# A change to a kernel

A Trainium2 kernel in Tile. Each change is traced through the code before it is run; then its result is given, and at the end why.

## The kernel

This version passes the check below. Parts that the changes do not touch are left out, as marked.

~~~python
import math
from contextlib import ExitStack
import concourse.bass as bass
import concourse.tile as tile
from concourse import mybir
from concourse.masks import make_identity
from concourse._compat import with_exitstack
F32 = mybir.dt.float32
F32R = mybir.dt.float32r
BF16 = mybir.dt.bfloat16
I32 = mybir.dt.int32
U32 = mybir.dt.uint32
AF = mybir.ActivationFunctionType
ALU = mybir.AluOpType
AX = mybir.AxisListType
ET = mybir.EngineType
PSUM = bass.MemoryType.PSUM
DRAM = bass.MemoryType.DRAM
P = 128
D = 256
KC = D // P
H = 8
C = D // H
NE = 8
EPS = 1e-5
NEG = -1.0e30
FAR = float(1 << 20)
# ... lines 28 to 34 stand in the diff
    return bass.AP(tensor=ap.tensor, offset=ap.offset, ap=[[0, P], [1, n]])
def view(ap, offset, dims):
    return bass.AP(tensor=ap.tensor, offset=ap.offset + offset, ap=dims)
def rev(ap):
    (ps, pn), (fs, fn) = [list(d) for d in ap.ap]
    return bass.AP(tensor=ap.tensor, offset=ap.offset + fs * (fn - 1), ap=[[ps, pn], [-fs, fn]])
@with_exitstack
def gps_kernel(ctx: ExitStack, tc: tile.TileContext, a: dict, out: bass.AP, dbg=None):
# ... lines 43 to 45 left out
    E = a["src"].shape[0]
    NT = -(-N // P)
    NP = NT * P
    LAST = N - (NT - 1) * P
    EP = max(d for d in range(1, P + 1) if E % d == 0)
    EC = E // EP
    EPAD = -(-E // (8 * UB)) * 8 * UB
    EROW = EPAD // P
    NU = -(-E // UB) + NT - 1
# ... lines 55 to 65 stand in the diff
    quads = [range(t, min(t + 4, NT)) for t in range(0, NT, 4)]
    const = ctx.enter_context(tc.tile_pool(name="const", bufs=1))
    dram = ctx.enter_context(tc.tile_pool(name="dram", bufs=1, space=DRAM))
    ident = const.tile([P, P], F32, name="ident")
    make_identity(nc, ident)
    iota2 = const.tile([P, 2 * P], F32, name="iota2")
    iota = iota2[:, :P]
    iota2b = const.tile([P, 2 * P], BF16, name="iota2b")
    iota_b = iota2b[:, :P]
    pcol = const.tile([P, 1], F32, name="pcol")
    with tc.tile_pool(name="ints", bufs=1) as ints:
        iota_i = ints.tile([P, 2 * P], I32, name="iota_i")
        nc.gpsimd.iota(iota_i, pattern=[[1, 2 * P]], base=0, channel_multiplier=0)
# ... lines 79 to 81 left out
        nc.gpsimd.iota(pcol_i, pattern=[[1, 1]], base=0, channel_multiplier=1)
        nc.vector.tensor_copy(pcol, pcol_i)
    ones = const.tile([P, P], F32, name="ones")
    nc.vector.memset(ones, 1.0)
    upper = const.tile([P, P], F32, name="upper")
    nc.vector.tensor_scalar(upper, iota, pcol, None, op0=ALU.is_gt)
    upper_eq = const.tile([P, P], F32, name="upper_eq")
    nc.vector.tensor_scalar(upper_eq, iota, pcol, None, op0=ALU.is_ge)
    valid = const.tile([P, 1], F32, name="valid")
    nc.vector.tensor_scalar(valid, pcol, float(LAST), None, op0=ALU.is_lt)
    blockmask = const.tile([P, P], F32, name="blockmask")
    nc.vector.memset(blockmask, 0.0)
    for h in range(P // C):
        s = slice(h * C, (h + 1) * C)
        nc.vector.memset(blockmask[s, s], 1.0 / N)
# ... lines 97 to 103 stand in the diff
    start_b = const.tile([P, NT + 1], F32, name="start_b")
    ed = {k: dram.tile([EROW, P], t, name=f"ed_{k}") for k, t in (("src", I32), ("dst", I32), ("w", F32))}
    xl_tab = dram.tile([NP, XW], F32, name="xl_tab")
# ... lines 107 to 117 stand in the diff
            )
            tc.keep_in_program_order(w)
            yield
    clear = clear_edges()
    def some(gen, n):
        for _ in range(n):
            next(gen, None)
# ... lines 125 to 134 left out
    def layer_norm(pool, xs, outs, factors=None):
# ... lines 136 to 142 left out
        for i, xt in enumerate(xs):
            st = pool.tile([P, 6], F32, tag="ln_st", name="ln_st")
# ... lines 145 to 153 left out
    def transpose_in(psum, src, dst, tag="tp"):
# ... lines 155 to 187 left out
    def mm(ps, pairs, pin=False):
        for i, (l, r) in enumerate(pairs):
            w = nc.tensor.matmul(ps, lhsT=l, rhs=r, start=i == 0, stop=i == len(pairs) - 1)
            if pin and i == 0:
                tc.keep_in_program_order(w)
# ... lines 193 to 204 left out
        EW = EPAD // P
# ... lines 206 to 213 left out
        gt = pool.tile([P, EW], F32, name="oo_gt")
        cnt = pool.tile([P, 1], F32, name="oo_cnt")
        nc.vector.tensor_tensor(gt, f[:, :EW], f[:, 1:], op=ALU.is_gt)
        nc.vector.tensor_reduce(cnt, gt, axis=AX.X, op=ALU.add)
        ps = psum.tile([1, 1], F32, name="oo_ps")
        nc.tensor.matmul(ps, lhsT=cnt, rhs=ones[:, 0:1], start=True, stop=True)
# ... lines 220 to 229 left out
        ps = psum.tile([P, 2, P], F32, tag="cs_ps", name="cs_ps")
        nc.tensor.matmul(ps[:EP, 0, :nd], lhsT=upper[:EP, :EP], rhs=cnt, start=True, stop=True)
        nc.tensor.matmul(ps[:EP, 1, :nd], lhsT=ones[:EP, :EP], rhs=cnt, start=True, stop=True)
        tot = pool.tile([EP, nd], F32, tag="cs_tot", name="cs_tot")
        nc.vector.tensor_copy(tot, ps[:EP, 1, :nd])
        base = pool.tile([EP, nd], F32, tag="cs_base", name="cs_base")
# ... lines 236 to 260 left out
        key = pool.tile([EP, EC], F32, name="cs_key")
# ... lines 262 to 281 left out
        EW = EPAD // P
# ... lines 283 to 287 left out
        nc.vector.tensor_scalar(dg, ident, r, None, op0=ALU.mult)
        ps = psum.tile([P, P], F32, tag="bs", name="bs_ps")
        nc.tensor.matmul(ps, lhsT=ones, rhs=dg, start=True, stop=True)
# ... lines 291 to 294 left out
        nc.vector.tensor_scalar(lt, ps, thr, None, op0=ALU.is_lt, op1=ALU.add, accum_out=k)
# ... lines 296 to 298 left out
        row = pool.tile([NB1, EW], I32, name="bs_row")
# ... lines 300 to 305 left out
        st = pool.tile([NB1, 1], F32, name="bs_st")
# ... lines 307 to 309 left out
        ps = psum.tile([P, P], F32, tag="bs", name="bs_ps2")
        nc.tensor.matmul(ps[:, :NB1], lhsT=ones[:NB1, :], rhs=dg[:NB1, :NB1], start=True, stop=True)
        nc.vector.tensor_copy(start, ps[:, :NB1])
    def unit_rows(pool, psum, start, B, n, keys):
        lg = B.bit_length() - 1
        ng = -(-n // P)
        T = lambda nm, sh, dt=F32: pool.tile(sh, dt, name=f"u{B}_{nm}")
        si = T("si", [P, NT + 1], I32)
# ... lines 318 to 339 left out
        nc.gpsimd.iota(uc_i, pattern=[[P, ng]], base=0, channel_multiplier=1)
# ... lines 341 to 348 left out
        nc.vector.tensor_reduce(b, m, axis=AX.X, op=ALU.add)
        nc.vector.tensor_mul(m, m, dv.unsqueeze(1).to_broadcast([P, ng, NT]))
        t = T("t", [P, ng])
        nc.vector.tensor_reduce(t, m, axis=AX.X, op=ALU.add)
# ... lines 353 to 372 left out
            ps = psum.tile([P, P], F32, tag="bs", name="u_ps")
# ... lines 374 to 376 left out
    def local_dst(pool, b, d, B, name, dt):
        ng = b.shape[1]
        b128 = pool.tile([P, ng], F32, name=name + "_b")
        nc.vector.tensor_scalar_mul(b128, b, float(P))
        df = pool.tile([P, ng, B], F32, name=name + "_f")
        dl = pool.tile([P, ng, B], dt, name=name)
# ... lines 383 to 388 left out
    def to_columns(psum, rows_, B, dst, eng):
        ng = rows_.shape[1]
        J = B // P
        for i in range(ng):
            ps = psum.tile([P, J, P], F32, tag="cols", name="ps_cols")
            for j in range(J):
                nc.tensor.transpose(ps[:, j, :], rows_[:, i, j * P : (j + 1) * P], ident)
            o = dst[:, i * J * P : (i + 1) * J * P].rearrange("p (u j) -> p j u", j=J)
            eng(o, ps)
    def gcn_blocks(pool, psum, e_src, e_dl, blk_b, over):
        ng = -(-NGB // P)
# ... lines 400 to 406 stand in the diff
        to_columns(psum, got["src"][1], P, e_src, nc.vector.tensor_copy)
        di, df = got["dst"]
# ... lines 409 to 416 stand in the diff
        nc.vector.scalar_tensor_tensor(
# ... lines 418 to 459 stand in the diff
            tc.keep_in_program_order(w)
            yield
            tc.keep_in_program_order(nc.vector.tensor_add(e_n, e_n, eq[:, k : k + EW]))
# ... lines 463 to 485 stand in the diff
    NTILE = NGP * UB
    e_src = gp.tile([P, NTILE], I32, name="e_src")
# ... lines 488 to 493 stand in the diff
    dl_d = dram.tile([NGP * P, UB], BF16, name="dl_d")
    dst_d = dram.tile([NGP * P + 1, UB], F32, name="dst_d")
    NTP = -(-NG * GT // P)
    fl_d = dram.tile([NTP * P * H, 4 * P], BF16, name="fl_d")
    thr_d = dram.tile([2 * (GT + 1), P], F32, name="thr_d")
    row_d = dram.tile([NG, 2 * H * (GT + 1)], F32, name="row_d")
    one_d = dram.tile([NG, 2 * P], F32, name="one_d")
    def log_weights(pool, w, lw, B):
        ng = w.shape[1]
# ... lines 503 to 511 left out
    def gat_units(pool, psum, start):
# ... lines 513 to 525 left out
        nc.vector.tensor_scalar(unit_o, o, float(NT), None, op0=ALU.add)
        yield
        sf = pool.tile([P, NGP, UB], F32, name="gu_sf")
        nc.vector.tensor_copy(sf, got["src"])
        to_columns(psum, sf, UB, e_src, nc.vector.tensor_copy)
        yield
        df, dl = local_dst(pool, b, got["dst"], UB, "gu_dl", F32)
# ... lines 533 to 541 left out
        ends = pool.tile([1, 2], F32, name="gu_ends")
# ... lines 543 to 572 left out
        ps = psum.tile([P, P], F32, tag="bs", name="ps_thr")
# ... lines 574 to 597 left out
        sf = pool.tile([P, got["src"].shape[1], P], F32, name="cu_sf")
        nc.vector.tensor_copy(sf, got["src"])
        to_columns(psum, sf, P, e_src, nc.vector.tensor_copy)
        _, dl = local_dst(pool, b, got["dst"], P, "cu_dl", F32)
        to_columns(psum, dl, P, e_dl, nc.scalar.copy)
    with tc.tile_pool(name="ep", bufs=1) as ep, tc.tile_pool(name="eps", bufs=1, space=PSUM) as eps:
# ... lines 604 to 609 left out
        with tc.If(unsorted > 0):
            with tc.tile_pool(name="cs", bufs=1) as cs, tc.tile_pool(
# ... lines 612 to 614 left out
    with tc.tile_pool(name="p0", bufs=1) as p0, tc.tile_pool(name="p0w", bufs=2) as p0w, tc.tile_pool(
        name="ps0g", bufs=1, space=PSUM
    ) as ps0g:
        log_exp_tables()
        g_ps = [ps0g.tile([P, D + 1], F32, name=f"g_ps{c}") for c in range(KC)]
        with tc.tile_pool(name="ps0", bufs=2, space=PSUM) as ps0:
# ... lines 621 to 684 left out
            with tc.tile_pool(name="eq", bufs=1) as eq, tc.tile_pool(
                name="eqs", bufs=1, space=PSUM
# ... lines 687 to 699 stand in the diff
                    pass
        ga = [p0.tile([P, D + 1], F32, name=f"ga{c}") for c in range(KC)]
# ... lines 702 to 704 left out
        with tc.tile_pool(name="ps0b", bufs=2, space=PSUM) as psb:
# ... lines 706 to 713 left out
            def with_bias(w, b, name):
                t = load_w(p0, a[w], name)
                row = p0.tile([1, D], F32, name=name + "_b")
# ... lines 717 to 749 left out
            for i in range(KC):
                ps = psb.tile([P, D], F32, tag="b", name="ps_m0")
                mm(ps, [(wq[:, c, i * P : (i + 1) * P], a0[c]) for c in range(KC)])
                nc.vector.tensor_copy(m0[:, i, :], ps)
            ps = psb.tile([P, D], F32, tag="b", name="ps_c0")
            mm(ps[0:1, :], [(bq[:, c : c + 1], a0[c]) for c in range(KC)])
            nc.vector.tensor_add(bias0, bias0, ps[0:1, :])
    sums_scope = ExitStack()
# ... lines 758 to 764 stand in the diff
    QT = GT // 4
    att8 = gp.tile([P, KC, QT, 4 * H], F32, name="att8")
    nc.vector.memset(att8, 0.0)
    for h in range(H):
        r = slice(h * C % P, h * C % P + C)
# ... lines 770 to 779 left out
    def reg(row, u, eng, top):
        return nc.values_load(
            row[0:1, u : u + 1], engines=[eng], min_val=0, max_val=top,
            skip_runtime_bounds_check_because="from counts of at most all buckets",
        )
    GH = GT // 2
    with tc.tile_pool(name="gatg", bufs=3) as gg, tc.tile_pool(name="gatw", bufs=2) as gw, tc.tile_pool(
        name="psg", bufs=2, space=PSUM
    ) as psg:
        st = {}
# ... lines 790 to 845 left out
        def softmax(g):
# ... lines 847 to 865 left out
            nc.tensor.matmul(
                aT, lhsT=al.rearrange("p t h -> p (t h)"), rhs=ident, is_transpose=True,
                start=False, stop=True, skip_group_check=True,
            )
            fw = gw.tile([P, P], F32, tag="fw", name="fw")
            nc.vector.tensor_tensor_scan(fw, fl[:, 0, :], aT, NEG, op0=ALU.add, op1=ALU.max)
            bw = gw.tile([P, P], F32, tag="bw", name="bw")
            nc.vector.tensor_tensor_scan(rev(bw), rev(fl[:, 1, :]), rev(fw), NEG, op0=ALU.add, op1=ALU.max)
# ... lines 874 to 880 stand in the diff
            nc.vector.tensor_copy(cx[:, 0, :, 1:], rp[:, 0, :].rearrange("o (t h) -> o h t", h=H))
            nc.vector.tensor_copy(cx[:, 1, :, :GT], rp[:, 1, :].rearrange("o (t h) -> o h t", h=H))
            cy = gw.tile([1, 2, H, GT + 1], F32, tag="cy", name="cy", bufs=3)
            s["carry"] = cy
            fy = [cy[:, k, :, :].rearrange("o h t -> o (h t)") for k in range(2)]
            fx = [cx[:, k, :, :].rearrange("o h t -> o (h t)") for k in range(2)]
# ... lines 887 to 890 left out
            dm = gw.tile([1, H], F32, tag="dm", name="dm")
            nc.vector.tensor_sub(dm, cy[:, 0, :, 0], cy[:, 1, :, 0])
# ... lines 893 to 899 stand in the diff
                )
            cl = psg.tile([P, 2], F32, tag="sm", name="cl")
            for k in range(2):
                nc.tensor.transpose(cl[:, k : k + 1], ct[:, k, :], ident[0:1, 0:1])
            cc = gw.tile([P, 2], F32, tag="cc", name="cc")
# ... lines 905 to 916 left out
            sc = psg.tile([P, H + 1], F32, tag="agg", name="sc")
# ... lines 918 to 925 left out
        def sums(u, acc):
            s, i = st[u // GU], u % GU
            if i % 2 == 0:
# ... lines 929 to 936 left out
                nc.vector.tensor_mul(xh, xh, xq[:, :, D : D + H].unsqueeze(3).to_broadcast([P, 4, H, C]))
            ps = psg.tile([P, XW], F32, tag="agg", name="ps_agg")
            mm(ps, [(s["oh"][:, i % 2 * 2 + j, :], tile_of(s, 2 * i + j)) for j in range(2)])
            new = gw.tile([P, XW], F32, tag="acc", name="acc", bufs=3)
            nc.vector.scalar_tensor_tensor(new, acc, keep[:, u : u + 1], ps, op0=ALU.mult, op1=ALU.add)
            o = reg(unit_o, u, ET.Activation, NT)
# ... lines 943 to 949 stand in the diff
                some(clear, it % 3 != 1)
            if 1 <= it <= NG:
# ... lines 952 to 970 left out
    BK = 256
    REG0 = NP + BK
    NBK = (2 * N + NE * (BK - 1)) // BK
    XI = D + 2
# ... lines 975 to 985 left out
    def places(psum, hot, n):
        ct = psum.tile([P, 8, NE], F32, tag="ct", name="ct")
# ... lines 988 to 991 left out
        for i in range(n):
            nc.tensor.matmul(
                ct[:, i + 1 :, :], lhsT=ones, rhs=hot[:, i : i + 1, :].to_broadcast([P, 7 - i, NE]),
                start=False, stop=i == n - 1,
            )
        return ct
    nodes = ExitStack()
    xp = nodes.enter_context(tc.tile_pool(name="xp", bufs=1))
    X = xp.tile([P, NT, D], F32, name="X")
# ... lines 1001 to 1009 stand in the diff
    deg = xp.tile([P, NT], F32, name="deg")
    nc.vector.tensor_scalar(oob, valid, -FAR, FAR, op0=ALU.mult, op1=ALU.add)
    io8 = iota[:, :NE]
    m0_scope = ExitStack()
    m0p = m0_scope.enter_context(tc.tile_pool(name="m0", bufs=1))
# ... lines 1015 to 1018 left out
    none = m0p.tile([P, BK // P, XI], F32, name="none")
    def scatter_edges():
        for c in range(EW):
# ... lines 1022 to 1033 left out
            yield
    scatter = scatter_edges()
    anchor = []
    with tc.tile_pool(name="m0g", bufs=2) as mg, tc.tile_pool(
        name="m0s", bufs=2, space=PSUM
# ... lines 1039 to 1045 stand in the diff
        nc.sync.dma_start(buf0[NE * REG0 :, :].rearrange("(j p) f -> p j f", p=P), none)
        wg = load_w(mg, a["Wg"], "wg")
        bg = load_bc(mg, a["bg"], "bg")
        off0 = mg.tile([P, NE], F32, name="off0", bufs=1)
        nc.vector.tensor_scalar(off0, io8, float(REG0), -1.0, op0=ALU.mult, op1=ALU.add)
        tok_i = mg.tile([P, NT], I32, name="tok_i", bufs=1)
        nc.gpsimd.iota(tok_i, pattern=[[P, NT]], base=0, channel_multiplier=1)
        nc.vector.tensor_copy(tok, tok_i)
        cnt = mg.tile([P, NE], F32, name="cnt", bufs=1)
        for grp in tb_groups:
# ... lines 1056 to 1109 left out
            ct = places(ms1, mf, n)
# ... lines 1111 to 1144 left out
        nc.gpsimd.iota(kio_i, pattern=[[1, NBK]], base=0, channel_multiplier=0)
# ... lines 1146 to 1152 left out
        nc.vector.tensor_reduce(ecol, ge, axis=AX.X, op=ALU.add)
        nc.vector.tensor_mul(ge, ge, nb.unsqueeze(1).to_broadcast([P, NBK, NE]))
        before = mg.tile([P, NBK], F32, name="before", bufs=1)
        nc.vector.tensor_reduce(before, ge, axis=AX.X, op=ALU.add)
# ... lines 1157 to 1161 left out
        nc.vector.scalar_tensor_tensor(before, ecol, float(REG0), before, op0=ALU.mult, op1=ALU.add)
# ... lines 1163 to 1176 left out
    with tc.tile_pool(name="m0b", bufs=2) as mb, tc.tile_pool(name="m0p", bufs=2, space=PSUM) as mp:
        def expert_in(k):
            r = nc.values_load(
                blk_r[0:1, k : k + 1], engines=[ET.SP], min_val=0, max_val=NE * REG0,
                skip_runtime_bounds_check_because="a block of an expert's region, or of no tokens",
            )
            e = nc.values_load(
                blk_e[0:1, k : k + 1], engines=[ET.SP], min_val=0, max_val=NE - 1,
                skip_runtime_bounds_check_because="cut to the experts",
# ... lines 1186 to 1188 left out
            w1 = mb.tile([P, KC, F0], F32, tag="w1", name="w1")
# ... lines 1190 to 1225 left out
        def expert_out(s, k):
            xb = s["xb"]
            id_ = mb.tile([P, 2], F32, tag="id", name="id_")
# ... lines 1229 to 1233 left out
            for j in range(2):
# ... lines 1235 to 1241 left out
                w = nc.gpsimd.indirect_dma_start(
                    out=y_d, out_offset=bass.IndirectOffsetOnAxis(ap=id_i[:, j : j + 1], axis=0),
                    in_=y, in_offset=None, bounds_check=2 * NP - 1, oob_is_err=False,
                )
                tc.declare_no_dep(w.ins, group="y0", reason="each choice has a row of its own")
                tc.add_to_no_dep_group("y0", w.ins)
                anchor.append(w.ins)
# ... lines 1249 to 1254 stand in the diff
                expert_hidden(ex[k])
            if k + 1 < NBK:
                ex[k + 1] = expert_in(k + 1)
            some(scatter, 4 if k < NBK - 8 else 2)
# ... lines 1259 to 1261 left out
        nc.vector.tensor_scalar(dinv, deg, 1.0, None, op0=ALU.add)
        rsqrt(mb, dinv, "dinv_")
    m0_scope.close()
    F1 = a["gcn_W1"].shape[1]
    tabs = [dram.tile([NP, 3 * F1], BF16, name=f"gcn_tab{i}") for i in range(2)]
    with tc.tile_pool(name="p4", bufs=1) as p4:
# ... lines 1268 to 1283 left out
        w1 = load_w(p4, a["mix_w1"], "mw1")
# ... lines 1285 to 1287 left out
        b2 = load_bc(p4, a["mix_b2"], "mb2")
        wg5 = load_w(p4, a["gate_w"], "wg5")
# ... lines 1290 to 1295 stand in the diff
        sq = p4.tile([P, NT], F32, name="sq")
        nc.vector.reciprocal(sq, dinv)
        def start_sums():
            nc.vector.tensor_mul(
                gacc[:, :NT, :], gb1.unsqueeze(1).to_broadcast([P, NT, F1]), sq.unsqueeze(2).to_broadcast([P, NT, F1])
            )
        start_sums()
        def split3(pool, ts, v):
            n = v.shape[1]
            r = pool.tile([P, 7, F1], F32, tag="s3", name="s3", bufs=1)[:, :n, :]
            part = [h3[:, ts, k * F1 : (k + 1) * F1] for k in range(3)]
            nc.scalar.copy(part[0], v)
            nc.vector.tensor_sub(r, v, part[0])
            nc.vector.tensor_copy(part[1], r)
            nc.vector.tensor_sub(r, r, part[1])
# ... lines 1311 to 1316 stand in the diff
                xg = X[:, t0 : t0 + n, :]
                for k in range(2):
                    y = p4a.tile([P, 7, D], F32, tag="y", name="y4")
                    load_tiles(y, y_d[k * NP : k * NP + N, :], grp, nc.sync)
# ... lines 1321 to 1349 left out
        psk_scope = ExitStack()
        p4w = psk_scope.enter_context(tc.tile_pool(name="p4w", bufs=2))
        psc = psk_scope.enter_context(tc.tile_pool(name="psc", bufs=2, space=PSUM))
        with tc.tile_pool(name="mw", bufs=2) as mw, tc.tile_pool(name="msk", bufs=1, space=PSUM) as msk, tc.tile_pool(
# ... lines 1354 to 1368 left out
                    ps = mps.tile([P, 2 * D], F32, tag="mm", name="ps_kv")
# ... lines 1370 to 1422 left out
                ps = mps.tile([P, 2 * D], F32, tag="mm", name="ps_sv")
# ... lines 1424 to 1433 left out
                ps = mps.tile([P, 2 * D], F32, tag="mm", name="ps_r")
# ... lines 1435 to 1438 left out
                ps = mps.tile([P, 2 * D], F32, tag="mm", name="ps_bq")
# ... lines 1440 to 1445 left out
                ps = mps.tile([P, 2 * D], F32, tag="mm", name="ps_m1")
                mm(ps[:, :D], [(kvs[c][:, cs], w1[:, c, :]) for c in range(KC)])
                nc.vector.tensor_add(m1[:, i, :], ps[:, :D], w1[:, i, :])
                ps = mps.tile([P, 2 * D], F32, tag="mm", name="ps_c1")
                mm(ps[:, :1], [(w1[:, c, cs], bkq[:, c : c + 1]) for c in range(KC)])
                nc.vector.tensor_add(c1[:, i : i + 1], ps[:, :1], b1[:, i : i + 1])
        with tc.tile_pool(name="mg", bufs=2) as mw, tc.tile_pool(name="mgs", bufs=2, space=PSUM) as mps:
# ... lines 1453 to 1456 left out
                    ps = mps.tile([P, 2 * P], F32, tag="mm", name="ps_g")
# ... lines 1458 to 1469 left out
        def gathered(i):
            for u in range(NGB):
                b = nc.values_load(
                    blk_b1[0:1, u : u + 1], engines=[ET.DVE], min_val=0, max_val=NT - 1,
                    skip_runtime_bounds_check_because="a bucket of destinations",
# ... lines 1475 to 1480 left out
                oh = p4w.tile([P, 2 * P], BF16, tag="oh1", name="oh1")
                w = nc.vector.tensor_scalar(oh, iota2b, e_dl1[:, u : u + 1], None, op0=ALU.is_equal)
                tc.keep_in_program_order(w)
                ps = psc.tile([P, 2, F1], F32, tag="agg", name="ps_conv")
                for k in range(2):
                    mm(ps[:, k, :], [(oh[:, k * P : (k + 1) * P], hj[:, q, :]) for q in range(3)], pin=True)
# ... lines 1487 to 1498 stand in the diff
                    nc.sync.dma_start(m[:, :n, :], edges_of(d, s0, n))
                    for j in range(n):
                        w = nc.tensor.matmul(
                            ps.rearrange("p k f -> p (k f)"), lhsT=m[:, j, :], rhs=h3[:, s0 + j, :],
                            start=s0 + j == 0, stop=s0 + j == NT - 1,
# ... lines 1504 to 1513 stand in the diff
        for grp in tb_groups:
            t0, n = grp[0], len(grp)
            t1 = t0 + n
            ts = slice(t0, t1)
            hs = p4w.tile([P, 7, F1], F32, tag="hs2", name="hs2", bufs=1)[:, :n, :]
            nc.vector.scalar_tensor_tensor(
                hs, gacc[:, ts, :], 0.0, dinv2[:, ts].unsqueeze(2).to_broadcast([P, n, F1]), op0=ALU.max, op1=ALU.mult,
# ... lines 1521 to 1526 left out
        with tc.tile_pool(name="bd", bufs=1) as bd, tc.tile_pool(name="bds", bufs=1, space=PSUM) as bds:
            tot = bd.tile([P, 1], F32, name="bd_tot")
# ... lines 1529 to 1536 left out
        with tc.If(bad > 0):
# ... lines 1538 to 1545 left out
            with tc.tile_pool(name="gu", bufs=1) as gu, tc.tile_pool(name="guw", bufs=2) as guw, tc.tile_pool(
                name="gus", bufs=1, space=PSUM
            ) as gus, tc.tile_pool(name="guc", bufs=2, space=PSUM) as guc:
# ... lines 1549 to 1552 left out
                def convolve_all(i):
                    for u in range(NU1):
                        b = nc.values_load(
                            u_b[0:1, u : u + 1], engines=[ET.DVE], min_val=0, max_val=NT - 1,
                            skip_runtime_bounds_check_because="from counts of at most all buckets",
# ... lines 1558 to 1565 left out
                        ps = guc.tile([P, F1], F32, tag="agg", name="ps_u")
                        mm(ps, [(oh, hj[:, q, :]) for q in range(3)])
                        acc_b = gacc[:, bass.ds(b, 1), :].rearrange("p o f -> p (o f)")
# ... lines 1569 to 1585 left out
        with tc.tile_pool(name="g5", bufs=2) as g5, tc.tile_pool(name="g5s", bufs=2, space=PSUM) as s5, tc.tile_pool(
# ... lines 1587 to 1615 left out
                        pt = s5.tile([F1, P], F32, tag="at", name="ps_at")
# ... lines 1617 to 1660 left out
                pos = g5.tile([P, 7], F32, tag="pos", name="pos")
# ... lines 1662 to 1683 left out
    with tc.tile_pool(name="p5", bufs=2) as p5, tc.tile_pool(name="ps5", bufs=2, space=PSUM) as ps5:
# ... lines 1685 to 1758 left out
        for k, (e, r0, n) in enumerate(steps):
# ... lines 1760 to 1765 left out
    with tc.tile_pool(name="fx", bufs=2) as fx, tc.tile_pool(name="fxs", bufs=1, space=PSUM) as fxs:
        tot = fx.tile([P, 1], F32, name="fx_tot")
        nc.vector.tensor_reduce(tot, odd, axis=AX.X, op=ALU.add)
        ps = fxs.tile([1, 1], F32, name="fx_ps")
        nc.tensor.matmul(ps, lhsT=tot, rhs=ones[:, 0:1], start=True, stop=True)
        nc.vector.tensor_copy(nodd, ps)
        some = nc.values_load(
            nodd[0:1, 0:1], min_val=0, max_val=NE * CP * D, skip_runtime_bounds_check_because="a count"
        )
# ... lines 1775 to 1808 left out
    cols = lambda b: b.reshape(-1, P).T
# ... lines 1810 to 1849 left out
~~~

## The check

Each version is built for the chip and then run in the instruction-level simulator with its race detector on. The run must end, and the outputs must be finite and agree with the reference within bounds. A version can fail by a data race, a semaphore race, a deadlock, NaN or inf, wrong values, a read of memory that it has not written, or a refusal by the build. The simulator fills memory that was never written with NaN and refuses most reads of bytes that still belong to an earlier tile. Tile gives a tile its slot at its first write; tiles of one tag take their slots in the order in which the code first writes them, while other ready work may be reordered; a deadlock over slots is found when the kernel is built. The race detector takes semaphore waits and drains, with what follows from them, as order. Queue order serves between TensorE's matmuls and transposes, except in the row-tile case below; on another engine it does not order a compute instruction's write after an earlier compute instruction's read, whatever the distance. It also counts as data races, when nothing orders them, two engines on one PSUM bank and 32-partition quadrant, reads included; two matmuls from different row tiles of one tiling mode into one bank and quadrant; and two Pool instructions in which different Q7 cores both read or both write the same 16 partitions, the cores being counted from each operand's start partition. A wait on an engine's compute instruction covers its earlier compute instructions. Most reads of SBUF or PSUM bytes last written under another tensor's name are refused, padding included.

## Change 1, to the kernel above

~~~diff
--- before.py
+++ after.py
@@ -28,7 +28,8 @@
 UB = 256
 GU = 8
 GT = GU * UB // P
-KD = 56
+LK = 6
+KD = 1 << LK
 SB = 64
 XW = D + H + 1
 def bcast(ap, n):
@@ -55,11 +56,12 @@
     NG = -(-NU // GU)
     NU = NG * GU
     NU1 = -(-E // P) + NT - 1
-    NGB = min(200, E // P)
-    EG = NGB * P
-    EW = -(-(E - EG) // P)
-    ANS = NT << 20
-    assert NT <= SB and EG + P * EW + KD <= EPAD
+    NGB = min(176, E // P)
+    EW = -(-E // P) - NGB
+    EM = P * EW
+    NV = min(32, NT)
+    ANS = NV << 20
+    assert NT <= SB and EW + NGB <= EROW and EW >= KD
     def rows(t):
         return LAST if t == NT - 1 else P
     tb_groups = [range(t, min(t + 7, NT)) for t in range(0, NT, 7)]
@@ -97,7 +99,8 @@
     zacc = const.tile([P, XW], F32, name="zacc")
     nc.vector.memset(zacc, 0.0)
     dinv = const.tile([P, NT], F32, name="dinv")
-    over = const.tile([P, 2], F32, name="over")
+    over = const.tile([P, 3], F32, name="over")
+    n_rows = const.tile([P, 1], F32, name="n_rows")
     row_i = const.tile([P, NT], I32, name="row_i")
     m0 = const.tile([P, KC, D], F32, name="m0")
     bias0 = const.tile([1, D], F32, name="bias0")
@@ -107,11 +110,13 @@
     xr_tab = dram.tile([NP, 2 * D], F32, name="xr_tab")
     xnT_d = dram.tile([NT, P, KC * P], F32, name="xnT_d")
     edges_d = dram.tile([ANS, 1], BF16, name="edges_d")
+    key_d = dram.tile([KD + EM + KD, 1], F32, name="key_d")
+    row0_d = dram.tile([NP + P + 1, 1], F32, name="row0_d")
     def edges_of(d, s0, n):
         return view(edges_d, (d << 20) + s0 * P, [[SB * P, P], [P, n], [1, P]])
     def clear_edges():
         z = 448
-        for d in range(NT):
+        for d in range(NV):
             w = nc.sync.dma_start(
                 view(edges_d, d << 20, [[SB * P, P], [z, NT * P // z], [1, z]]),
                 zacc.bitcast(BF16)[:, :z].unsqueeze(1).to_broadcast([P, NT * P // z, z]),
@@ -400,7 +405,11 @@
         got = {}
         for k in ("src", "dst"):
             i = pool.tile([P, ng, P], I32, name=f"gb_{k}")
-            nc.sync.dma_start(i, ed[k][: ng * P, :].rearrange("(g p) e -> p g e", p=P))
+            if ng * P > NGB:
+                nc.vector.memset(i[:, ng - 1, :], 0 if k == "src" else int(FAR))
+            for g in range(ng):
+                n = min(P, NGB - g * P)
+                nc.sync.dma_start(i[:n, g, :], ed[k][EW + g * P : EW + g * P + n, :])
             f = pool.tile([P, ng, P], F32, name=f"gb_{k}f")
             nc.vector.tensor_copy(f, i)
             got[k] = (i, f)
@@ -409,8 +418,8 @@
         nc.vector.tensor_single_scalar(di[:, :, 0], di[:, :, 0], 7, op=ALU.logical_shift_right)
         b = pool.tile([P, ng], F32, name="gb_b")
         nc.vector.tensor_copy(b, di[:, :, 0])
-        bi = pool.tile([1, ng * P], I32, name="gb_bi")
-        nc.sync.dma_start(bi, view(ed["dst"], 0, [[1, 1], [P, ng * P]]))
+        bi = pool.tile([1, NGB], I32, name="gb_bi")
+        nc.sync.dma_start(bi, view(ed["dst"], EM, [[1, 1], [P, NGB]]))
         nc.vector.tensor_single_scalar(bi, bi, 7, op=ALU.logical_shift_right)
         nc.vector.tensor_copy(blk_b, bi)
         dl = pool.tile([P, ng, P], F32, name="gb_dl")
@@ -418,42 +427,79 @@
             dl, b.unsqueeze(2).to_broadcast([P, ng, P]), -float(P), df, op0=ALU.mult, op1=ALU.add
         )
         to_columns(psum, dl, P, e_dl, nc.scalar.copy)
-        gt = pool.tile([P, ng, P], F32, name="gb_gt")
-        nc.vector.tensor_scalar(gt, dl, float(2 * P), None, op0=ALU.is_ge)
-        if ng * P > NGB:
-            live = pool.tile([P, 1], F32, name="gb_live")
-            nc.vector.tensor_scalar(live, pcol, float(NGB - (ng - 1) * P), None, op0=ALU.is_lt)
-            nc.vector.tensor_scalar(gt[:, ng - 1, :], gt[:, ng - 1, :], live, None, op0=ALU.mult)
-        nc.vector.tensor_reduce(over, gt.rearrange("p g e -> p (g e)"), axis=AX.X, op=ALU.add)
-    mid = slice(KD, KD + EW)
-    def edge_keys(pool, key):
-        L = EW + 2 * KD
-        di = pool.tile([P, L], I32, name="ek_di")
-        nc.sync.dma_start(di, view(ed["dst"], EG - KD, [[EW, P], [1, L]]))
-        si = pool.tile([P, L], I32, name="ek_si")
-        nc.sync.dma_start(si, view(ed["src"], EG - KD, [[EW, P], [1, L]]))
-        df = pool.tile([P, L], F32, name="ek_df")
-        nc.vector.tensor_copy(df, di)
-        nc.vector.tensor_copy(key, si)
+        nc.vector.tensor_scalar(dl, dl, float(2 * P), None, op0=ALU.is_ge)
+        nc.vector.scalar_tensor_tensor(df, df, FAR, dl, op0=ALU.is_lt, op1=ALU.mult)
+        nc.vector.tensor_reduce(over, df.rearrange("p g e -> p (g e)"), axis=AX.X, op=ALU.add)
+    def edge_rows(pool, psum, key, e_at):
+        di = pool.tile([P, EW], I32, name="er_di")
+        nc.sync.dma_start(di, view(ed["dst"], 0, [[EW, P], [1, EW]]))
+        si = pool.tile([P, EW], I32, name="er_si")
+        nc.sync.dma_start(si, view(ed["src"], 0, [[EW, P], [1, EW]]))
+        pl = pool.tile([P, 1], I32, name="er_pl")
+        nc.vector.memset(pl, -1)
+        nc.sync.dma_start(pl[1:], view(ed["dst"], EW - 1, [[EW, P - 1], [1, 1]]))
+        df = pool.tile([P, EW + 1], F32, name="er_df")
+        nc.vector.tensor_copy(df[:, 1:], di)
+        nc.vector.tensor_copy(df[:, :1], pl)
+        t = pool.tile([P, EW], I32, name="er_t")
+        nc.gpsimd.iota(t, pattern=[[1, EW]], base=0, channel_multiplier=EW)
         yield
-        seg = pool.tile([P, L], F32, name="ek_seg")
-        nc.vector.memset(seg[:, 0:1], 0.0)
-        nc.vector.tensor_tensor(seg[:, 1:], df[:, 1:], df[:, : L - 1], op=ALU.not_equal)
-        nc.vector.tensor_tensor_scan(
-            seg, ones[:, 0:1].to_broadcast([P, L]), seg, 0.0, op0=ALU.mult, op1=ALU.add
-        )
-        nc.vector.scalar_tensor_tensor(key, seg, 8192.0, key, op0=ALU.mult, op1=ALU.add)
-        nc.vector.memset(key[0:1, :KD], -1.0)
+        pos = pool.tile([P, EW], F32, name="er_pos")
+        nc.vector.tensor_copy(pos, t)
+        st = pool.tile([P, EW], F32, name="er_st")
+        nc.vector.tensor_tensor(st, df[:, 1:], df[:, :EW], op=ALU.not_equal)
+        nc.vector.tensor_mul(st, st, pos)
+        w1 = ones[:, 0:1].to_broadcast([P, EW])
+        nc.vector.tensor_tensor_scan(st, w1, st, 0.0, op0=ALU.mult, op1=ALU.max)
+        ps = psum.tile([P, P], F32, tag="bs", name="er_ps")
+        nc.tensor.transpose(ps[0:1, :], st[:, EW - 1 :], ident)
+        row = pool.tile([1, P + 1], F32, name="er_row")
+        nc.vector.memset(row[:, 0:1], 0.0)
+        nc.vector.tensor_tensor_scan(row[:, 1:], ones[0:1, :], ps[0:1, :], 0.0, op0=ALU.mult, op1=ALU.max)
+        ps = psum.tile([P, P], F32, tag="bs", name="er_ps2")
+        nc.tensor.transpose(ps[:, 0:1], row[:, :P], ident[0:1, 0:1])
+        first = pool.tile([P, 1], F32, name="er_first")
+        nc.vector.tensor_copy(first, ps[:, 0:1])
+        nc.vector.tensor_scalar(st, st, first, None, op0=ALU.max)
         yield
-        many = pool.tile([P, EW], F32, name="ek_many")
-        nc.vector.tensor_tensor(many, seg[:, mid], seg[:, 2 * KD :], op=ALU.is_equal)
-        nc.vector.scalar_tensor_tensor(many, df[:, mid], FAR, many, op0=ALU.is_lt, op1=ALU.mult)
-        nc.vector.tensor_reduce(over[:, 0:1], many, axis=AX.X, op=ALU.add)
+        nc.vector.tensor_sub(t, pos, st)
+        nc.vector.tensor_single_scalar(t, t, KD - 1, op=ALU.bitwise_and)
+        nc.vector.tensor_scalar(st, t, 0.0, None, op0=ALU.is_equal)
+        nc.vector.tensor_tensor_scan(pos, w1, st, 0.0, op0=ALU.mult, op1=ALU.add)
+        tot = pool.tile([P, 1], F32, name="er_tot")
+        nc.vector.tensor_copy(tot, pos[:, EW - 1 :])
+        ps = psum.tile([P, P], F32, tag="bs", name="er_ps3")
+        nc.tensor.matmul(ps[:, 0:1], lhsT=upper, rhs=tot, start=True, stop=True)
+        nc.tensor.matmul(ps[:, 1:2], lhsT=ones, rhs=tot, start=True, stop=True)
+        nc.vector.tensor_copy(n_rows, ps[:, 1:2])
+        nc.vector.tensor_scalar(first, ps[:, 0:1], -1.0, None, op0=ALU.add)
+        vi = di
+        nc.vector.tensor_scalar(vi, pos, first, None, op0=ALU.add)
+        yield
+        nc.vector.tensor_scalar(st, vi, float(NV * P), None, op0=ALU.is_ge)
+        nc.vector.tensor_reduce(over[:, 0:1], st, axis=AX.X, op=ALU.add)
+        nc.vector.tensor_scalar(t, vi, 1023, 13, op0=ALU.bitwise_and, op1=ALU.logical_shift_left)
+        nc.vector.tensor_tensor(t, t, si, op=ALU.bitwise_or)
+        nc.vector.tensor_copy(st, t)
+        nc.sync.dma_start(view(key_d, KD, [[EW, P], [1, EW]]), st)
+        none = pool.tile([1, KD], F32, name="er_none")
+        nc.vector.memset(none, -1.0)
+        for o in (0, KD + EM):
+            nc.sync.dma_start(view(key_d, o, [[KD, 1], [1, KD]]), none)
+        nc.sync.dma_start(key, view(key_d, 0, [[EW, P], [1, EW + 2 * KD]]))
+        yield
+        nc.vector.tensor_single_scalar(e_at, vi, P - 1, op=ALU.bitwise_and)
+        for v, op0, k0, k1 in (
+            (vi, ALU.logical_shift_right, 7, 20), (si, ALU.bitwise_and, P - 1, 13),
+            (si, ALU.logical_shift_right, 7, 7),
+        ):
+            nc.vector.tensor_scalar(t, v, k0, k1, op0=op0, op1=ALU.logical_shift_left)
+            nc.vector.tensor_tensor(e_at, e_at, t, op=ALU.bitwise_or)
     def edge_counts(pool, key, e_n, e_b):
         nc.vector.memset(e_n, 1.0)
         nc.vector.memset(e_b, 0.0)
-        for k in range(1, KD + 1):
-            eq = pool.tile([P, EW + KD], BF16, tag="ec_eq", name="ec_eq")
+        for k in range(1, KD):
+            eq = pool.tile([P, EW + KD], BF16, tag="ec_eq", name="ec_eq", bufs=1)
             w = nc.vector.tensor_tensor(
                 eq[:, : EW + k], key[:, KD - k : KD + EW], key[:, KD : KD + EW + k], op=ALU.is_equal
             )
@@ -463,23 +509,51 @@
             tc.keep_in_program_order(nc.vector.tensor_add(e_b, e_b, eq[:, :EW]))
             yield
     def edge_places(pool, e_at, e_b):
-        di = pool.tile([P, EW], I32, name="ep_di")
-        nc.sync.dma_start(di, view(ed["dst"], EG, [[EW, P], [1, EW]]))
-        si = pool.tile([P, EW], I32, name="ep_si")
-        nc.sync.dma_start(si, view(ed["src"], EG, [[EW, P], [1, EW]]))
-        none = pool.tile([P, EW], BF16, name="ep_none")
-        nc.vector.tensor_scalar(none, di, float(NP), None, op0=ALU.is_ge)
         dead = pool.tile([P, EW], I32, name="ep_dead")
-        nc.vector.tensor_tensor(dead, none, e_b, op=ALU.max)
-        nc.vector.tensor_scalar_min(di, di, float(NP - 1))
-        nc.vector.tensor_single_scalar(e_at, dead, 26, op=ALU.logical_shift_left)
-        t = pool.tile([P, EW], I32, name="ep_t")
-        for v, op0, k0, k1 in (
-            (di, ALU.logical_shift_right, 7, 20), (di, ALU.bitwise_and, P - 1, 0),
-            (si, ALU.bitwise_and, P - 1, 13), (si, ALU.logical_shift_right, 7, 7),
-        ):
-            nc.vector.tensor_scalar(t, v, k0, k1, op0=op0, op1=ALU.logical_shift_left)
-            nc.vector.tensor_tensor(e_at, e_at, t, op=ALU.bitwise_or)
+        nc.vector.tensor_scalar_min(dead, e_b, 1.0)
+        nc.vector.tensor_single_scalar(dead, dead, 26, op=ALU.logical_shift_left)
+        nc.vector.tensor_tensor(e_at, e_at, dead, op=ALU.bitwise_or)
+    def matrix_rows(pool, psum, deg, row_b, over):
+        di = pool.tile([P, NT], I32, name="mr_di")
+        nc.vector.tensor_scalar(di, deg, float(KD - 1), None, op0=ALU.add)
+        nc.vector.tensor_single_scalar(di, di, LK, op=ALU.logical_shift_right)
+        n = pool.tile([P, NT], F32, name="mr_n")
+        nc.vector.tensor_copy(n, di)
+        ps = psum.tile([P, P], F32, tag="cols", name="mr_ps")
+        nc.tensor.matmul(ps[:, :NT], lhsT=upper, rhs=n, start=True, stop=True)
+        nc.tensor.matmul(ps[:, NT : 2 * NT], lhsT=ones, rhs=n, start=True, stop=True)
+        tot = pool.tile([P, NT], F32, name="mr_tot")
+        nc.vector.tensor_copy(tot, ps[:, NT : 2 * NT])
+        ends = pool.tile([P, NT], F32, name="mr_ends")
+        nc.vector.tensor_tensor_scan(ends, ones[:, :NT], tot, 0.0, op0=ALU.mult, op1=ALU.add)
+        nc.vector.tensor_sub(tot, ends, tot)
+        nc.vector.tensor_add(n, ps[:, :NT], tot)
+        ps = psum.tile([P, P], F32, tag="cols", name="mr_ps2")
+        nc.tensor.transpose(ps[:NT, :], n, ident)
+        rows_ = pool.tile([NT, P], F32, name="mr_rows")
+        nc.vector.tensor_copy(rows_, ps[:NT, :])
+        nc.sync.dma_start(view(row0_d, 0, [[P, NT], [1, P]]), rows_)
+        far = pool.tile([1, P + 1], F32, name="mr_far")
+        nc.vector.memset(far, FAR)
+        nc.sync.dma_start(view(row0_d, NP, [[P + 1, 1], [1, P + 1]]), far)
+        at = pool.tile([P, 2], F32, name="mr_at")
+        nc.vector.tensor_scalar_mul(at[:, 0:1], pcol, float(P))
+        nc.vector.tensor_scalar(at[:, 1:], n_rows, -1.0, None, op0=ALU.add)
+        nc.vector.scalar_tensor_tensor(at[:, 1:], at[:, 0:1], float(P - 1), at[:, 1:], op0=ALU.add, op1=ALU.min)
+        b = pool.tile([P, 2], F32, name="mr_b")
+        for k in range(2):
+            le = pool.tile([P, NT], F32, name=f"mr_le{k}")
+            nc.vector.tensor_scalar(
+                le[:, : NT - 1], ends[:, : NT - 1], at[:, k : k + 1], None, op0=ALU.is_le, op1=ALU.add,
+                accum_out=b[:, k : k + 1],
+            )
+        ps = psum.tile([P, P], F32, tag="cols", name="mr_ps3")
+        nc.tensor.transpose(ps[0:1, :], b[:, 0:1], ident)
+        nc.vector.tensor_copy(row_b, ps[0:1, :NV])
+        nc.vector.tensor_sub(b[:, 1:], b[:, 1:], b[:, 0:1])
+        nc.vector.tensor_scalar(b[:, 1:], b[:, 1:], 1.0, None, op0=ALU.is_gt)
+        nc.vector.tensor_tensor(over, at[:, 0:1], n_rows, op=ALU.is_lt)
+        nc.vector.tensor_mul(over, over, b[:, 1:])
     gat = ExitStack()
     gp = gat.enter_context(tc.tile_pool(name="gat", bufs=1))
     NGP = -(-NU // P)
@@ -488,6 +562,10 @@
     e_dl = gp.tile([P, NTILE], BF16, name="e_dl")
     e_lw = gp.tile([P, NTILE], F32, name="e_lw")
     key = gp.tile([P, EW + 2 * KD], F32, name="key")
+    edges_scope = ExitStack()
+    epl = edges_scope.enter_context(tc.tile_pool(name="edges", bufs=1, side="right"))
+    e_at = epl.tile([P, EW], I32, name="e_at")
+    e_n = epl.tile([P, EW], BF16, name="e_n")
     keep = gp.tile([P, NU], F32, name="keep")
     unit_b = gp.tile([1, NU], I32, name="unit_b")
     unit_o = gp.tile([1, NU], I32, name="unit_o")
@@ -687,13 +765,13 @@
             ) as eqs:
                 bucket_starts(eq, eqs, start_b)
                 pieces = gat_units(eq, eqs, start_b)
-                keys = edge_keys(eq, key)
+                keys = edge_rows(eq, eqs, key, e_at)
                 for gi, grp in enumerate(quads):
                     some(clear, gi >= 7)
                     next(pieces, None)
                     project(grp)
                     next(pieces, None)
-                    some(keys, gi >= 4)
+                    some(keys, gi >= 3)
                 for _ in pieces:
                     pass
                 for _ in keys:
@@ -758,7 +836,6 @@
     sp = sums_scope.enter_context(tc.tile_pool(name="sums", bufs=1, side="right"))
     accs = sp.tile([P, NT + 1, XW], F32, name="accs")
     nc.vector.memset(accs, 0.0)
-    e_m = sp.tile([P, EW], BF16, name="e_m")
     e_b = sp.tile([P, EW], BF16, name="e_b")
     att_g = gp.tile([P, KC], F32, name="att_g")
     nc.sync.dma_start(att_g, a["att_c"])
@@ -874,7 +951,7 @@
             rp = psg.tile([1, 2, P], F32, tag="sm", name="rp")
             nc.tensor.transpose(rp[:, 0, :], bw[:, P - 1 :], ident)
             nc.tensor.transpose(rp[:, 1, :], bw[:, 0:1], ident)
-            cx = gw.tile([1, 2, H, GT + 1], F32, tag="cx", name="cx")
+            cx = gw.tile([1, 2, H, GT + 1], F32, tag="cx", name="cx", bufs=1)
             prev = st[g - 1]["carry"][:, 0, :, GT] if g else carry0
             nc.vector.tensor_copy(cx[:, 0, :, 0], prev)
             nc.vector.memset(cx[:, 1, :, GT], NEG)
@@ -893,7 +970,7 @@
             nc.vector.tensor_scalar_min(dm, dm, 0.0)
             fr = f2[g % 2]
             nc.scalar.activation(fr[0:1, :H], dm, AF.Exp)
-            ct = gw.tile([1, 2, P], F32, tag="ct", name="ct")
+            ct = gw.tile([1, 2, P], F32, tag="ct", name="ct", bufs=1)
             for k in range(2):
                 nc.scalar.copy(
                     ct[:, k, :].rearrange("o (t h) -> o h t", h=H), cy[:, k, :, k : k + GT]
@@ -943,7 +1020,7 @@
             nc.scalar.copy(accs[:, bass.ds(o, 1), :].rearrange("p o f -> p (o f)"), new)
             return new
         acc = zacc
-        counts = edge_counts(gw, key, e_m, e_b)
+        counts = edge_counts(gw, key, e_n, e_b)
         for it in range(NG + 2):
             if it < NG:
                 group_in(it)
@@ -1001,9 +1078,8 @@
     NGC = -(-NGB // P) * P
     e_src1 = xp.tile([P, NGC], I32, name="e_src1")
     e_dl1 = xp.tile([P, NGC], F32, name="e_dl1")
-    blk_b1 = xp.tile([1, NGC], I32, name="blk_b1")
-    e_at = xp.tile([P, EW], I32, name="e_at")
-    e_n = xp.tile([P, EW], BF16, name="e_n")
+    blk_b1 = xp.tile([1, NGB], I32, name="blk_b1")
+    row_b1 = xp.tile([1, NV], I32, name="row_b1")
     xt = [X[:, t, :] for t in range(NT)]
     tok = xp.tile([P, NT], F32, name="tok")
     oob = xp.tile([P, 1], F32, name="oob")
@@ -1039,7 +1115,6 @@
     ) as ms, tc.tile_pool(name="m0t", bufs=1, space=PSUM) as ms1:
         with tc.tile_pool(name="em", bufs=1) as em:
             edge_places(em, e_at, e_b)
-            nc.vector.tensor_copy(e_n, e_m)
         some(scatter, 20)
         nc.vector.memset(none, 0.0)
         nc.vector.memset(none[:, :, D : D + 1], FAR)
@@ -1249,6 +1324,7 @@
         ex = {0: expert_in(0)}
         with tc.tile_pool(name="cu", bufs=1) as cu, tc.tile_pool(name="cus", bufs=1, space=PSUM) as cus:
             gcn_blocks(cu, cus, e_src1, e_dl1, blk_b1, over[:, 1:2])
+            matrix_rows(cu, cus, deg, row_b1, over[:, 2:3])
         some(scatter, 24)
         for k in range(NBK + 1):
             if k < NBK:
@@ -1290,6 +1366,7 @@
         bg5 = load_bc(p4, a["gate_b"], "bg5")
         rstd2, off2 = [p4.tile([P, NT], F32, name=f"{v}2") for v in ("rstd", "off")]
         gacc = p4.tile([P, NT + 1, F1], F32, name="gacc")
+        nc.vector.memset(gacc[:, NT, :], 0.0)
         h3 = p4.tile([P, NT, 3 * F1], BF16, name="h3")
         dinv2 = p4.tile([P, NT], F32, name="dinv2")
         nc.vector.tensor_mul(dinv2, dinv, dinv)
@@ -1311,6 +1388,7 @@
             nc.vector.tensor_copy(part[2], r)
         for _ in scatter:
             pass
+        edges_scope.close()
         with tc.tile_pool(name="p4a", bufs=2) as p4a, tc.tile_pool(name="ps4a", bufs=2, space=PSUM) as ps4:
             def normalise(grp):
                 n, t0 = len(grp), grp[0]
@@ -1487,12 +1565,26 @@
                 acc_b = gacc[:, bass.ds(b, 2), :]
                 tc.keep_in_program_order(nc.vector.tensor_add(acc_b, acc_b, ps))
                 yield
+        p4c = psk_scope.enter_context(tc.tile_pool(name="p4c", bufs=1))
         SC = -(-NT // 3)
         thirds = [(s, min(SC, NT - s)) for s in range(0, NT, SC)]
+        whose = p4c.tile([P, NV, 2 * P], BF16, name="whose")
+        def row_owners(d):
+            b = nc.values_load(
+                row_b1[0:1, d : d + 1], engines=[ET.SP], min_val=0, max_val=NT - 1,
+                skip_runtime_bounds_check_because="a bucket of destinations",
+            )
+            r0 = p4w.tile([P, 2 * P + 1], F32, tag="r0", name="r0")
+            nc.sync.dma_start(
+                r0, view(row0_d, 0, [[0, P], [P, NT], [1, 2 * P + 1]])[:, bass.ds(b, 1), :].rearrange("p o f -> p (o f)")
+            )
+            le = p4w.tile([P, 2 * P + 1], BF16, tag="le", name="le")
+            nc.vector.tensor_scalar(le, r0, -float(d * P), pcol, op0=ALU.add, op1=ALU.is_le)
+            nc.vector.tensor_sub(whose[:, d, :], le[:, : 2 * P], le[:, 1:])
         def convolve(i):
             rest = gathered(i)
             done = 0
-            for d in range(NT):
+            for d in range(NV):
                 ps = psc.tile([P, 3, F1], F32, tag="ed", name="ps_ed")
                 for s0, n in thirds:
                     m = p4w.tile([P, SC, P], BF16, tag="em", name="em", bufs=3)
@@ -1504,10 +1596,25 @@
                         )
                         if j == 0:
                             tc.keep_in_program_order(w)
+                if i == 0:
+                    row_owners(d)
                 t = p4w.tile([P, F1], F32, tag="et", name="et")
                 nc.vector.tensor_reduce(t, ps.rearrange("p k f -> p f k"), axis=AX.X, op=ALU.add)
-                nc.vector.tensor_add(gacc[:, d, :], gacc[:, d, :], t)
-                todo = (d + 1) * NGB // NT - done
+                t3 = p4w.tile([P, 3, F1], BF16, tag="et3", name="et3")
+                nc.scalar.copy(t3[:, 0, :], t)
+                nc.vector.tensor_sub(t, t, t3[:, 0, :])
+                nc.scalar.copy(t3[:, 1, :], t)
+                nc.vector.tensor_sub(t3[:, 2, :], t, t3[:, 1, :])
+                b = nc.values_load(
+                    row_b1[0:1, d : d + 1], engines=[ET.DVE], min_val=0, max_val=NT - 1,
+                    skip_runtime_bounds_check_because="a bucket of destinations",
+                )
+                ps = psc.tile([P, 2, F1], F32, tag="agg", name="ps_rows")
+                for k in range(2):
+                    mm(ps[:, k, :], [(whose[:, d, k * P : (k + 1) * P], t3[:, q, :]) for q in range(3)])
+                acc_b = gacc[:, bass.ds(b, 2), :]
+                tc.keep_in_program_order(nc.vector.tensor_add(acc_b, acc_b, ps))
+                todo = (d + 1) * NGB // NV - done
                 some(rest, todo)
                 done += todo
         convolve(0)
~~~

### Trace

1. Hunks in order.
- Constants: `KD` = 64, `NGB` ≤ 176, `EW = ceil(E/P) - NGB`, `EM = P*EW`, `NV = min(32, NT)`, `edges_d` shrinks to `NV << 20`.
- `over` becomes [P,3]; new `n_rows`, `key_d` [KD+EM+KD], `row0_d` [NP+P+1]; `clear_edges` runs over `NV`.
- `gcn_blocks`: reads rows `EW ..EW+NGB`, pads by memset, `bi` is [1,NGB].
- `edge_rows` replaces `edge_keys`: PSUM tag "bs", writes `key_d`, `key`, `e_at`, `n_rows`, `over[:,0:1]`.
- `edge_counts`: k to 63, `ec_eq` bufs=1; `edge_places` only ORs bit 26.
- `matrix_rows`: tag "cols", writes `row0_d`, `row_b1`, `over[:,2:3]`.
- New right-side pool "edges" (`e_at`, `e_n`), closed after the scatter; `cx`, `ct` bufs=1.
- `gacc[:, NT, :]` memset; `whose`, `row_owners`, and a second matmul stage in `convolve` on tag "agg".

2. `gcn_blocks`. With NGB=176, ng=2: g=0 loads 128 rows, g=1 loads 48 rows into `i[:48,1,:]`; partitions 48..127 hold the memset (0 or FAR). All of `i` is written before `tensor_copy(f, i)`. Pad rows have `df` = FAR, so `df < FAR` is 0 and the overflow count ignores them. The last row read is EW+NGB-1, bounded by `EW + NGB <= EROW`. `bi` and `blk_b1` are both [1,NGB]. This place is clean.

3. Run starts in `edge_rows`. `pl` is memset to -1, then partitions 1..127 receive element p*EW-1, the last destination of the previous partition. `st` = position where dst changes; the scan with `w1`=1 and max carries the latest start. The transpose of `st[:, EW-1:]` gives one row; `row[:,1:]` is its running max, `row[:, :P]` the exclusive form, transposed back into `first`. Edge 0 has st = 0, a correct start. `t & 63 == 0` marks a new matrix row every 64 edges of a node. The inclusive scan plus `upper` prefix minus 1 gives `vi`: partition 0, edge 0 has 1+0-1 = 0. `vi = di` is overwritten only after `df` copied it. The second matmul in `er_ps3` has start=True and clears bits, not data, and nothing accumulates afterwards.

4. Keys. `(vi & 1023) << 13 | si` stays under 2^23, exact in fp32; `si` < NP ≤ 64·128 = 8192 by `NT <= SB`. Two rows within 63 positions differ by less than 1024. `key_d` is written at [0,KD), [KD,KD+EM), [KD+EM,+KD); the read ends at 127·EW+EW+2KD = EM+2KD. Every byte has a writer under `key_d`. Equal keys lie in one row of at most 64 edges, so k = 1..63 suffices. `e_n` ≤ 64 is exact in bf16.

5. Places. `e_at` = (vi>>7)<<20 | (si&127)<<13 | (si>>7)<<7 | vi&127, matching `edges_of`: partition stride SB·P = 8192, tile stride 128. With vi < 4096 the value is under 2^25; bit 26 exceeds `ANS`. The removed "none" mask matters only for pad edges; the region [0,EM) holds real edges when NGB·128 ≥ pad, and EM ≤ E follows from NGB ≥ 1. The scatter's `bounds_check` line is left out.

6. Do bufs=1 tags deadlock? `eq` of trip k is read by two adds, both issued before trip k+1 writes. `cx` is consumed into `cy` and `ct` by the two transposes inside the same `softmax(g)` call; no later-group tile is needed to release either. The wait chain points backwards only.

7. Pool order. "edges" opens on the right before "sums"; the close of `sums_scope` is left out, and `e_b` of "sums" is last read in `edge_places`, before `edges_scope.close()`. `e_at` is written during the p0 phase, `e_n` by the memset in `edge_counts`, both before the scatter reads them.

8. Do `matrix_rows` and `edge_rows` count the same rows? `edge_rows` numbers rows over edges [0,EM) only, ceil(count/64) per node. `matrix_rows` uses ceil(`deg`/64). `deg` also feeds `dinv = rsqrt(deg + 1)` after the expert loop, so it is the full in-degree. For nodes wholly inside [0,EM) of the sorted list both agree. The node cut by EM can have fewer real rows than `deg` implies, and later nodes have none: their `row0` lies at or beyond the true rows. Rows ≥ `n_rows` were cleared and never scattered, so they add 0 to whichever node owns them. The writer of `deg` is left out; it is read here earlier than in the passing code, and the only visible work between is the expert loop and `scatter`.

9. Ownership. `row0[node]` = in-tile prefix + `ends - tot`. `b[p,0]` = number of tiles among the first NT-1 with `ends <= p*128`, the tile holding row 128p, at most NT-1. `r0` reads 257 values from b·128; for b = NT-1 the last index is NP+128, the final element of `far`. `le[p,j]` = row0[b·128+j] ≤ d·128+p; the difference of neighbours is 1 for exactly the node with row0[j] ≤ r < row0[j+1]; zero-degree nodes give 0. `whose` as lhsT contracts over rows and puts nodes on partitions, matching `gacc[:, ds(b,2), :]`. For b = NT-1 slot NT is read, which the new memset writes. In `convolve(1)` `whose` is already filled.

10. Overflow flags. `at[:,1]` = min(128p+127, n_rows-1); a span above one further tile sets `over[:,2]` only where 128p < n_rows. `n_rows` above NV·128 sets `over[:,0]`. The reduction of `over` into `tot` is left out; `over` is now fully written in three columns. The sizes N and E are not printed, so whether the fallback runs cannot be computed.

11. Operands and PSUM. `row_b ← ps[0:1,:NV]`, `tensor_add(n, ps, tot)` and the `row` scan each take one PSUM input. `scalar_tensor_tensor` on `at` has inputs starting on the same partition. `le` in `matrix_rows` is write-only. `ps_rows` shares "agg" with `ps_conv`, same shape, no new bank; k=0 finishes its three matmuls before k=1's start clears the bank, which the Trainium skill's page "PSUM — Partial Sum Buffer" says leaves the data. Matmuls complete in program order, and both tile kinds are first written in code order, each released by a later DVE add. In `eqs`, tag "bs" has one slot; each `er_ps*` tile is drained before the next `yield`. `whose` costs 32·256·2 = 16 KiB per partition; the total cannot be formed.

12. `t` in `convolve`: ScalarE reads it, DVE rewrites it, ScalarE reads again; all are static accesses that Tile orders. Register-offset reads of `row0_d` follow its two static writes.

13. Weighing. No printed line yields a certain fault. Possible ones, in order met: SBUF space (`whose`, `edge_rows` tiles, hinted by the three bufs=1 cuts), a builder refusal of a bf16 or int32 operand, the earlier read of `deg`. The riskiest new access is `gacc[:, ds(b,2), :]` with `r0` at b = NT-1, closed by `memset(gacc[:, NT, :], 0.0)` and the `far` write. A pass is the likelier outcome.

Verdict before the run: it passes the check (chance of passing: 60 in 100).

### Result

The version passed the check.

## Why change 1 passed

A near version read memory that it had not written, or went out of bounds:

~~~text
RuntimeError: Attempt to read data for sbuf tensor gacc_36538 (id: 4578) accessed memory that's potentially conflicting with
  - h0_36353 (line 1290, id: 4545)
~~~

From that version to this one:

~~~diff
--- before.py
+++ after.py
@@ -1367,4 +1367,5 @@
         rstd2, off2 = [p4.tile([P, NT], F32, name=f"{v}2") for v in ("rstd", "off")]
         gacc = p4.tile([P, NT + 1, F1], F32, name="gacc")
+        nc.vector.memset(gacc[:, NT, :], 0.0)
         h3 = p4.tile([P, NT, 3 * F1], BF16, name="h3")
         dinv2 = p4.tile([P, NT], F32, name="dinv2")
~~~

One exposed place is the new accumulation in `convolve`: `acc_b = gacc[:, bass.ds(b, 2), :]` with `b` loaded from `row_b1`, `max_val=NT - 1`. The window spans slots b and b+1, so at b = NT-1 it reaches slot NT, while `start_sums` writes only `gacc[:, :NT, :]`. The line `nc.vector.memset(gacc[:, NT, :], 0.0)` gives that slot a writer under the name `gacc` before `tensor_add(acc_b, acc_b, ps)` reads it.

The rule comes from the check and the message: most reads of SBUF or PSUM bytes last written under another tensor's name are refused. The near version lacks only the memset, and its run stopped on a read of `gacc_36538` conflicting with `h0_36353`. The message names no instruction; the reader is likely one of the two `ds(b, 2)` adds with b = NT-1.

The same window stands in `gathered` of the earlier passing kernel, with no memset among the printed lines. It was likely protected by the data: its blocks were the first `NGB` rows of the sorted edges, with low buckets. The change moves them to rows from `EW` on, the tail, whose bucket can reach NT-1 (not run separately).

On a chip the stale slot likely reaches no output, since the printed later read `gacc[:, ts, :]` stops below NT (not run).

The trace in hindsight. Step 9 decided it: "slot NT is read, which the new memset writes". It missed that `gathered`, now fed the tail rows, can reach that slot too.

Step 10 holds in "`n_rows` above NV·128 sets `over[:,0]`": the code tests `vi` with `is_ge` against `NV * P` and does not read `n_rows`, but the greatest `vi` is `n_rows` - 1, so the condition is the same.

Steps 5 (`bounds_check`), 7 (`sums_scope` close), 8 (`deg` writer) and 10 (`over` reduction) rested on left-out lines. The pass settles, in the simulator and for these inputs, SBUF space, operand legality and the earlier `deg` read. Whether the fallback under `tc.If(bad > 0)` ran stays open.

To carry over. When a change adds or re-aims a register-indexed window such as `ds(b, 2)` on a tile with a spare last slot, take b at its `max_val` and find the line that writes that slot under the tile's own name before the first read.
